# A change to a kernel

A Trainium2 kernel in raw Bass. Each change is traced through the code before it is run; then its result is given, and at the end why.

## The inputs

The reference program's inputs, by name, type and shape:

~~~text
x: float32 [4, 1024, 256]
ctx_768: float32 [4, 64, 192]
L0_xattn_Wq: float32 [256, 256]
L0_xattn_bq: float32 [256]
L0_xattn_Wk: float32 [192, 256]
L0_xattn_bk: float32 [256]
L0_xattn_Wv: float32 [192, 256]
L0_xattn_bv: float32 [256]
L0_ffn_Wg: float32 [8, 256]
L0_ffn_W1: float32 [8, 256, 1024]
L0_ffn_b1: float32 [8, 1024]
L0_ffn_W2: float32 [8, 1024, 256]
L0_ffn_b2: float32 [8, 256]
~~~

## The kernel

This version passes the check below. Parts that the changes do not touch are left out, as marked.

~~~python
from contextlib import ExitStack
import concourse.bass as bass
from concourse import mybir
P = 128
F32 = mybir.dt.float32
F32R = mybir.dt.float32r
BF16 = mybir.dt.bfloat16
I32 = mybir.dt.int32
ALU = mybir.AluOpType
ACT = mybir.ActivationFunctionType
AX = mybir.AxisListType
EPS = 1e-5
# ... lines 13 to 15 left out
def upto(value):
    return max(value, 0) if isinstance(value, int) else value
def xattn_moe(nc, x, ctx_in, Wq, bq, Wk, bk, Wv, bv, Wg, W1, b1, W2, b2, out):
    B, S, D = x.shape
    T = B * S
    KEYS, CD = ctx_in.shape[1:]
    E, _, H = W1.shape
    C = int(round(TOP_K * T * CAP_RATIO / E))
    TILES = T // P
    PAIRS = TILES // 2
    PB = PAIRS // B
    KD = D // P
    HC = H // P
    CR = CD - P
# ... lines 30 to 33 left out
    SLOTS = ST * P
    UNITS = E * UE
# ... lines 36 to 41 stand in the diff
            return stack.enter_context(nc.sbuf_tensor(name, shape, dt))
        def sem(name):
# ... lines 44 to 50 stand in the diff
        zeros = sb("zeros", [P, ROW])
        b1_sb = sb("b1_sb", [E * HC, P])
        b1T = sb("b1T", [P, E * HC])
# ... lines 54 to 64 left out
        def tmp(name, shape, dt=F32):
            return early.enter_context(nc.sbuf_tensor(name, shape, dt))
# ... lines 67 to 71 left out
        before = tmp("before", [P, P], BF16)
        ones_bf = tmp("ones_bf", [P, P], BF16)
        ones = tmp("ones", [P, P])
        mean_w = tmp("mean_w", [P, P])
        minus_half = tmp("minus_half", [P, 2])
# ... lines 77 to 98 stand in the diff
        var1 = tmp("var1", [P, 2, 2])
        rstd1 = tmp("rstd1", [P, 2, 2])
        score = tmp("score", [P, 2, 2, KEYS])
        nmax = tmp("nmax", [P, 2, 2])
        prob = tmp("prob", [P, 2, 2, KEYS])
# ... lines 104 to 110 stand in the diff
        nmean2 = tmp("nmean2", [P, 2, 2])
# ... lines 112 to 123 stand in the diff
        choice = tmp("choice", [P, TOP_K, TILES])
        hot = tmp("hot", [P, TOP_K, TILES, E], BF16)
        rest = tmp("rest", [P, TILES, E])
# ... lines 127 to 146 left out
        h_hi = [sb(f"h_hi{i}", [P, HC, UT * P], F32R) for i in range(2)]
        h_lo = [sb(f"h_lo{i}", [P, HC, UT * P], F32R) for i in range(2)]
# ... lines 149 to 169 stand in the diff
        route = sem("route")
        counts_made = sem("counts_made")
        hot_made, hot_free = sem("hot_made"), sem("hot_free")
        table_made, slots_ready = sem("table_made"), sem("slots_ready")
        w1_in, w2_in = sem("w1_in"), sem("w2_in")
        b2_in = [sem("b2_in0"), sem("b2_in1")]
        w1_hi_made, w1_lo_made, w2_hi_made, w2_lo_made = sem("w1_hi_made"), sem("w1_lo_made"), sem("w2_hi_made"), sem("w2_lo_made")
        rows_in = [sem(f"rows_in{i}") for i in range(3)]
        unit_token_made, gate_copied = sem("unit_token_made"), sem("gate_copied")
        turned, in_hi_made, in_lo_made = sem("turned"), sem("in_hi_made"), sem("in_lo_made")
        up_made, gelu_made, h_hi_made, h_lo_made = sem("up_made"), sem("gelu_made"), sem("h_hi_made"), sem("h_lo_made")
# ... lines 181 to 187 stand in the diff
            if isinstance(i, int):
                return view[i]
            names = "abc"[:len(view.shape) - 1]
            return view[bass.ds(i, 1)].rearrange(f"o {' '.join(names)} -> (o {names[0]}) {' '.join(names[1:])}")
        def cols(ap, start, size):
# ... lines 193 to 204 stand in the diff
                    step(it, u, False)
            for u in range(BODY):
                step(UNITS // BODY - 1, u, True)
# ... lines 208 to 210 left out
            return (UT - 1) * P + tile_rows(u, UT - 1)
        block = stack.enter_context(nc.Block())
# ... lines 213 to 234 stand in the diff
                sp.dma_start(w2_raw[:], one(w2_view, e)).then_inc(w2_in, 16)
# ... lines 236 to 258 stand in the diff
            def step3(it, u, last):
                e = 2 * it + u // UE
                if last and u >= UE:
                    return
                if u % UE == 0:
                    sp.wait_ge(w1_hi_made, 4 * e + 4)
                    sp.wait_ge(w1_lo_made, 4 * e + 4)
                    load_w1(e + 1)
                    sp.wait_ge(w2_hi_made, 4 * e + 4)
                    sp.wait_ge(w2_lo_made, 4 * e + 4)
                    load_w2(e + 1)
                    sp.wait_ge(y_summed, UT * UE * e + 1)
                    load_b2(e + 1, (u // UE + 1) % 2)
            steps_of_part3(sp, step3)
            sp.wait_ge(y_added, 16 * (UT * UNITS + 1))
        @block.gpsimd
        def _(pool):
            n = 0
            def const(ins):
                nonlocal n
# ... lines 279 to 284 stand in the diff
            const(pool.memset(minus_half[:], -0.5))
            const(pool.iota(iota_slot[:], [[1, P]], base=0, channel_multiplier=0, **small))
# ... lines 287 to 292 left out
            pool.wait_ge(zeroed, 4)
            const(pool.affine_select(out=scan_keep[:], in_=scan_keep[:], compare_op=ALU.is_gt, fill=0.0, base=0, pattern=[[0, TOP_K * E], [1, TILES]], channel_multiplier=0))
# ... lines 295 to 300 stand in the diff
                    pool.wait_ge(score_scaled, upto(pair - 1))
                    pool.sem_inc(pool_waits, 1)
# ... lines 303 to 324 stand in the diff
                for b in range(4):
                    pool.wait_ge(w1_hi_made, 4 * e + b + 1)
                    pool.tensor_tensor(w1l[:, b], raw[:, b], w1h[:, b].bitcast(F32), ALU.subtract).then_inc(w1_lo_made, 1)
            def w2_low(e, par):
                w2h, w2l, raw = (a[:].rearrange("p (b c) d -> p b (c d)", b=4) for a in (w2_hi[par], w2_lo[par], w2_raw))
                for b in range(4):
                    pool.wait_ge(w2_hi_made, 4 * e + b + 1)
                    pool.tensor_tensor(w2l[:, b], raw[:, b], w2h[:, b].bitcast(F32), ALU.subtract).then_inc(w2_lo_made, 1)
# ... lines 333 to 336 left out
            def gather(it, u):
                ring, index = u % 3, u % BODY
                unit = BODY * it + u
                pool.tensor_copy(unit_token[:, index], cols(slot_token, UT * unit, UT)).then_inc(unit_token_made, 1)
                pool.wait_ge(unit_token_made, unit + 1)
                pool.sem_inc(pool_waits, 1)
                for j in range(UT):
                    n_rows = tile_rows(u, j)
                    pool.indirect_dma_start(
# ... lines 346 to 356 stand in the diff
            def step3(it, u, last):
# ... lines 358 to 369 left out
                for j in range(UT):
# ... lines 371 to 373 left out
                    pool.sem_inc(pool_waits, 1)
# ... lines 375 to 379 left out
        @block.scalar
        def _(act):
# ... lines 382 to 387 stand in the diff
                    act.wait_ge(pinv_made, upto(pair - 2))
# ... lines 389 to 414 stand in the diff
                act.copy(w1h[:, b], raw[:, b]).then_inc(w1_hi_made, 1)
            def w2_high(e, par, b):
                w2h, raw = (a[:].rearrange("p (b c) d -> p b (c d)", b=4) for a in (w2_hi[par], w2_raw))
                act.copy(w2h[:, b], raw[:, b]).then_inc(w2_hi_made, 1)
# ... lines 419 to 424 left out
            def input_high(it, u):
                unit, N = BODY * it + u, unit_cols(u)
                for k in range(KD):
                    act.wait_ge(turned, unit + 1)
                    act.wait_ge(up_made, upto(HC * (unit - 1) + 1))
                    act.copy(in_hi[u % 2][:, k, 0:N], ps_turn[k][:, 0:N]).then_inc(in_hi_made, 1)
            def gelu(it, u, c):
                unit, N = BODY * it + u, unit_cols(u)
                e, chunk = 2 * it + u // UE, HC * u + c
                n = HC * unit + c
                act.wait_ge(up_made, n + 2)
# ... lines 436 to 442 stand in the diff
            input_high(0, 1)
# ... lines 444 to 462 left out
        def _(dve):
            for begun in (y_summed, y_ready):
                dve.sem_inc(begun, 1)
            dve.memset(zeros[:], 0.0).then_inc(zeroed, 1)
            dve.memset(ones[:], 1.0).then_inc(zeroed, 1)
# ... lines 468 to 470 left out
            dve.memset(mean_w[:], 1.0 / D).then_inc(zeroed, 1)
            dve.memset(gathered[:], 0.0).then_inc(zeroed, 1)
            done = 0
            def prep(ins):
# ... lines 475 to 519 stand in the diff
                    dve.sem_inc(dve_waits, 1)
# ... lines 521 to 570 stand in the diff
                nonlocal n
                n += 1
                ins.then_inc(route, 1)
# ... lines 574 to 580 stand in the diff
                then(dve.tensor_tensor(same[:], left[:], wide(best[:, k]), ALU.is_equal))
                then(dve.tensor_tensor(same[:], same[:], iota_e8[:], ALU.mult))
                then(dve.tensor_reduce(choice[:, k], same[:], AX.X, ALU.min))
# ... lines 584 to 619 left out
            def input_low(it, u):
                unit, N, ring = BODY * it + u, unit_cols(u), u % 3
# ... lines 622 to 645 left out
            def step3(it, u, last):
# ... lines 647 to 654 left out
                for j in range(UT):
                    m, tile = tile_rows(u, j), UT * unit + j
                    dve.wait_ge(down_made, tile + 2)
                    dve.tensor_tensor(y_sum[0:m, j], ps_y[j][0:m, 0:D], b2_wide[0:m, par], ALU.add).then_inc(y_summed, 1)
                    dve.wait_ge(y_summed, tile + 2)
                    dve.tensor_scalar(y_out[0:m, j], y_sum[0:m, j], gate_of[0:m, u % 3, j:j + 1], None, ALU.mult).then_inc(y_ready, 1)
            steps_of_part3(dve, step3)
        @block.tensor
        def _(pe):
# ... lines 664 to 670 stand in the diff
                ins = pe.transpose(bank[0][0:CR, B * KEYS + n * P:B * KEYS + (n + 1) * P], ctx_sb[:, n, P:CD], ident[:])
            ins.then_inc(prep_pe, 1)
            for i in range(KD):
# ... lines 674 to 710 stand in the diff
                    for k in range(KD):
                        for t in range(2):
# ... lines 713 to 761 stand in the diff
            for k in range(TOP_K):
                half = slice(k * E * TILES, (k + 1) * E * TILES)
# ... lines 764 to 774 left out
            def turn(it, u):
                unit, ring = BODY * it + u, u % 3
# ... lines 777 to 783 left out
            def up(it, u):
# ... lines 785 to 790 left out
                for c in range(HC):
                    chunk, cut = HC * u + c, slice(c * P, (c + 1) * P)
                    to = ps_up[chunk % 3][:, 0:N]
# ... lines 794 to 800 left out
            def down(it, u):
# ... lines 802 to 806 left out
                for j in range(UT):
                    m = tile_rows(u, j)
                    to = ps_y[j][0:m, 0:D]
# ... lines 810 to 829 left out
def kernel(**inputs):
# ... lines 831 to 840 left out
    B, S, D = inputs["x"].shape
# ... lines 842 to 845 left out
~~~

## The check

Each version is built for the chip and then run in the instruction-level simulator with its race detector on. The run must end, and the outputs must be finite and agree with the reference within bounds. A version can fail by a data race, a semaphore race, a deadlock, NaN or inf, wrong values, a read of memory that it has not written, or a refusal by the build. The simulator fills memory that was never written with NaN and refuses most reads of bytes that still belong to an earlier tile.

## Change 1, to the kernel above

~~~diff
--- before.py
+++ after.py
@@ -36,6 +36,7 @@
     BODY = 2 * UE
     ROW = D + E
     NT = E * ST
+    KG = KEYS + E
     assert KD == 2 and PB == 4 and ST % UT == 0 and UE == 3 and KEYS == 64 and P < CD <= 2 * P and TILES % 2 == 0
     with ExitStack() as stack:
         def sb(name, shape, dt=F32):
@@ -44,7 +45,7 @@
             return stack.enter_context(nc.semaphore(name))
         rows_dram = nc.dram_tensor("rows_scratch", (T + P, ROW), F32).ap()
         bank = [stack.enter_context(nc.psum_tensor(f"bank{i}", [P, 512], F32)) for i in range(8)]
-        ps_xT, ps_score, ps_pT, ps_att, ps_x2T, ps_logit = bank[0:6]
+        ps_xT, ps_score, ps_pT, ps_att = bank[0], bank[1], bank[2], bank[3:5]
         ps_prefix, ps_total, ps_table = bank[5], bank[6], bank[7]
         ps_up, ps_turn, ps_y = bank[0:3], bank[3:5], bank[5:8]
         ident = sb("ident", [P, P])
@@ -77,22 +78,27 @@
         scan_keep = tmp("scan_keep", [P, TOP_K * E, TILES])
         wq_sb = tmp("wq_sb", [P, KD, D])
         wk_sb = tmp("wk_sb", [P, 2, D])
-        wv_sb = tmp("wv_sb", [P, 2, D])
+        wv_sb = tmp("wv_sb", [P, 2, ROW])
         ctx_sb = tmp("ctx_sb", [P, 2, CD])
         ctxT = tmp("ctxT", [P, 2, B * KEYS])
         bq_sb = tmp("bq_sb", [P, KD])
         bk_sb = tmp("bk_sb", [P, KD])
         bq_wide = tmp("bq_wide", [P, KD, P])
-        bv_sb = tmp("bv_sb", [KEYS, D])
+        bv_col = tmp("bv_col", [P, KD])
+        bv_wide = tmp("bv_wide", [P, KD, KEYS])
+        bv_sb = tmp("bv_sb", [KEYS, ROW])
         wqT = tmp("wqT", [P, KD, D])
+        wvT = tmp("wvT", [P, KD, CD])
         keyT = tmp("keyT", [P, KD, B * KEYS])
         a_raw = tmp("a_raw", [P, KD, B * KEYS])
-        a_sb = tmp("a_sb", [P, KD, B * KEYS])
+        a_sb = tmp("a_sb", [P, KD, B, KG])
         c_sb = tmp("c_sb", [P, B * KEYS])
-        v_sb = tmp("v_sb", [KEYS, B, D])
+        v_sb = tmp("v_sb", [KEYS, B, ROW])
         wg_sb = tmp("wg_sb", [E, D])
+        wg_mean = tmp("wg_mean", [E, 2])
+        wg_mid = tmp("wg_mid", [E, D])
         wgT = tmp("wgT", [P, KD, E])
-        x_sb = tmp("x_sb", [P, 4, 2, D])
+        x_sb = tmp("x_sb", [P, 4, 2, ROW])
         xT = tmp("xT", [P, 2, KD, 2 * P])
         stat1 = tmp("stat1", [P, 2, 2, 6])
         mv1 = tmp("mv1", [P, 2, 2, 2])
@@ -104,7 +110,7 @@
         psum_row = tmp("psum_row", [P, 2, 2])
         pinv = tmp("pinv", [P, 2, 2])
         pT = tmp("pT", [KEYS, 2, 2 * P])
-        x1 = tmp("x1", [P, 2, 2, D])
+        x1 = tmp("x1", [P, 2, 2, ROW])
         stat2 = tmp("stat2", [P, 2, 2, 6])
         mv2 = tmp("mv2", [P, 2, 2, 2])
         var2 = tmp("var2", [P, 2, 2])
@@ -112,12 +118,11 @@
         rstd2 = tmp("rstd2", [P, 2, 2])
         shift2 = tmp("shift2", [P, 2, 2])
         rows = tmp("rows", [P, 4, 2, ROW])
-        x2T = tmp("x2T", [P, 2, KD, 2 * P])
-        gmax = tmp("gmax", [P, 2, 2])
-        gsub = tmp("gsub", [P, 2, 2, E])
-        gexp = tmp("gexp", [P, 2, 2, E])
-        gsum = tmp("gsum", [P, 2, 2])
-        ginv = tmp("ginv", [P, 2, 2])
+        gmax = tmp("gmax", [P, 2, 4])
+        gsub = tmp("gsub", [P, 2, 4, E])
+        gexp = tmp("gexp", [P, 2, 4, E])
+        gsum = tmp("gsum", [P, 2, 4])
+        ginv = tmp("ginv", [P, 2, 4])
         gates = tmp("gates", [P, TILES, E])
         best = tmp("best", [P, TOP_K, TILES])
         same = tmp("same", [P, TILES, E])
@@ -149,21 +154,20 @@
         y_sum = sb("y_sum", [P, UT, D])
         y_out = sb("y_out", [P, UT, D])
         attn_in, b1_in, wg_in = sem("attn_in"), sem("b1_in"), sem("wg_in")
-        pad_stored = sem("pad_stored")
         consts = sem("consts")
         zeroed = sem("zeroed")
         prep_pe, prep_dve = sem("prep_pe"), sem("prep_dve")
         pool_waits, act_waits, dve_waits, pe_waits = sem("pool_waits"), sem("act_waits"), sem("dve_waits"), sem("pe_waits")
         x_in = [sem(f"x_in{i}") for i in range(4)]
         xT_made, xT_copied, scores_made, scores_read = sem("xT_made"), sem("xT_copied"), sem("scores_made"), sem("scores_read")
+        xg_copied = sem("xg_copied")
         stats1_made, mv1_made, var1_made, rstd1_made = sem("stats1_made"), sem("mv1_made"), sem("var1_made"), sem("rstd1_made")
         score_scaled = sem("score_scaled")
         probs_made, pT_made, pT_copied, att_made = sem("probs_made"), sem("pT_made"), sem("pT_copied"), sem("att_made")
         pinv_made, x1_made, stats2_made, mv2_made = sem("pinv_made"), sem("x1_made"), sem("stats2_made"), sem("mv2_made")
         var2_made, rstd2_made, shift2_made, rows_made = sem("var2_made"), sem("rstd2_made"), sem("shift2_made"), sem("rows_made")
         x1_stored = [sem(f"x1_stored{i}") for i in range(2)]
-        rows_stored = [sem(f"rows_stored{i}") for i in range(4)]
-        x2T_made, x2T_copied, logits_made = sem("x2T_made"), sem("x2T_copied"), sem("logits_made")
+        rows_stored = [sem(f"rows_stored{i}") for i in range(2)]
         gmax_made, gsub_made, gexp_made, gsum_made, ginv_made, gates_made, rows_gated = (
             sem("gmax_made"), sem("gsub_made"), sem("gexp_made"), sem("gsum_made"), sem("ginv_made"),
             sem("gates_made"), sem("rows_gated"))
@@ -181,7 +185,7 @@
         down_made, y_summed, y_ready, y_added = sem("down_made"), sem("y_summed"), sem("y_ready"), sem("y_added")
         x_pairs = x.rearrange("b s d -> (b s) d").rearrange("(n t p) d -> n p t d", t=2, p=P)
         out_pairs = out[0:T, :].rearrange("(n t p) d -> n p t d", t=2, p=P)
-        rows_pairs = rows_dram[0:T, :].rearrange("(n t p) d -> n p t d", t=2, p=P)
+        rows_batches = rows_dram[0:T, :].rearrange("(n t p) d -> n p t d", t=4, p=P)
         w1_view = W1.rearrange("e (k p) h -> e p k h", p=P)
         w2_view = W2.rearrange("e (c p) d -> e p c d", p=P)
         def one(view, i):
@@ -193,12 +197,16 @@
             return ap[:, start:start + size] if isinstance(start, int) else ap[:, bass.ds(start, size)]
         def steps_of_part1(eng, step):
             for s in range(PB):
-                step(0, s, [s - lag >= 0 for lag in range(4)])
+                step(0, s, [s - lag >= 0 for lag in range(5)])
             with eng.Fori(1, PAIRS // PB) as it:
                 for j in range(PB):
-                    step(it, j, [True] * 4)
-            for s in range(PAIRS, PAIRS + 3):
-                step(PAIRS // PB, s - PAIRS, [s - lag < PAIRS for lag in range(4)])
+                    step(it, j, [True] * 5)
+            for s in range(PAIRS, PAIRS + PB):
+                step(PAIRS // PB, s - PAIRS, [s - lag < PAIRS for lag in range(5)])
+        def gates_due(it, j):
+            return j % 2 == 1 and not (isinstance(it, int) and it == 0)
+        def gate_batch(it, j):
+            return 2 * it + (j - 3) // 2
         def steps_of_part3(eng, step):
             with eng.Fori(0, UNITS // BODY - 1) as it:
                 for u in range(BODY):
@@ -213,22 +221,24 @@
         @block.sync
         def _(sp):
             def load_x(pair, ring):
-                sp.dma_start(x_sb[:, ring], one(x_pairs, pair)).then_inc(x_in[ring], 16)
+                sp.dma_start(x_sb[:, ring, :, 0:D], one(x_pairs, pair)).then_inc(x_in[ring], 16)
             sp.dma_start(ctx_sb[:], ctx_in.rearrange("b k c -> (b k) c").rearrange("(n p) c -> p n c", p=P)).then_inc(attn_in, 16)
             for w, t in ((Wk, wk_sb), (Wv, wv_sb)):
-                sp.dma_start(t[:, 0, :], w[0:P, :]).then_inc(attn_in, 16)
-                sp.dma_start(t[0:CR, 1, :], w[P:CD, :]).then_inc(attn_in, 16)
+                sp.dma_start(t[:, 0, 0:D], w[0:P, :]).then_inc(attn_in, 16)
+                sp.dma_start(t[0:CR, 1, 0:D], w[P:CD, :]).then_inc(attn_in, 16)
             sp.dma_start(wq_sb[:], Wq.rearrange("(k p) h -> p k h", p=P)).then_inc(attn_in, 16)
             with nc.allow_non_contiguous_dma(reason="two columns of 128 biases"):
                 sp.dma_start(bq_sb[:], bq.rearrange("(k p) -> p k", p=P)).then_inc(attn_in, 16)
                 sp.dma_start(bk_sb[:], bk.rearrange("(k p) -> p k", p=P)).then_inc(attn_in, 16)
-            sp.dma_start(bv_sb[:], bv.rearrange("(o d) -> o d", o=1).to_broadcast([KEYS, D])).then_inc(attn_in, 16)
+                sp.dma_start(bv_col[:], bv.rearrange("(k p) -> p k", p=P)).then_inc(attn_in, 16)
+            sp.dma_start(bv_sb[:, 0:D], bv.rearrange("(o d) -> o d", o=1).to_broadcast([KEYS, D])).then_inc(attn_in, 16)
+            sp.dma_start(wg_sb[:], Wg).then_inc(wg_in, 16)
             load_x(0, 0)
-            load_x(1, 1)
-            sp.dma_start(wg_sb[:], Wg).then_inc(wg_in, 16)
             sp.dma_start(b1_sb[:], b1.rearrange("e (c p) -> (e c) p", p=P)).then_inc(b1_in, 16)
             sp.wait_ge(zeroed, 1)
-            sp.dma_start(rows_dram[T:T + P, :], zeros[:]).then_inc(pad_stored, 16)
+            quarter = P // 4
+            for i, stored in enumerate(x1_stored + rows_stored):
+                sp.dma_start(rows_dram[T + i * quarter:T + (i + 1) * quarter, :], zeros[0:quarter, :]).then_inc(stored, 16)
             def load_w1(e):
                 sp.dma_start(w1_raw[:], one(w1_view, e)).then_inc(w1_in, 16)
             def load_w2(e):
@@ -236,23 +246,14 @@
             def load_b2(e, ring):
                 sp.dma_start(b2_wide[:, ring], (b2[e:e + 1] if isinstance(e, int) else b2[bass.ds(e, 1)]).to_broadcast([P, D])).then_inc(b2_in[ring], 16)
             def step1(it, j, on):
-                ahead = j + 2
-                if on[0] and not (isinstance(it, int) and 4 * it + ahead >= PAIRS):
-                    sp.wait_ge(x1_made, upto(4 * it + ahead - 3))
-                    load_x(4 * it + ahead, ahead % 4)
-                if on[1]:
-                    sp.wait_ge(x1_made, 4 * it + j)
-                    sp.dma_start(one(out_pairs, 4 * it + j - 1), x1[:, (j - 1) % 2]).then_inc(x1_stored[(j - 1) % 2], 16)
-                if on[3]:
-                    sp.wait_ge(rows_gated, upto(4 * it + j - 2))
-                    sp.dma_start(one(rows_pairs, 4 * it + j - 3), rows[:, (j - 3) % 4]).then_inc(rows_stored[(j - 3) % 4], 16)
-            for s in range(PB):
-                step1(0, s, [s - lag >= 0 for lag in range(4)])
-            with sp.Fori(1, PAIRS // PB - 1) as it:
-                for j in range(PB):
-                    step1(it, j, [True] * 4)
-            for s in range(PAIRS - PB, PAIRS + 3):
-                step1(s // PB, s % PB, [s - lag < PAIRS for lag in range(4)])
+                pair = 4 * it + j
+                if on[0] and not (isinstance(it, int) and pair == 0):
+                    sp.wait_ge(x1_made, upto(pair - 3))
+                    load_x(pair, j)
+                if on[4]:
+                    sp.wait_ge(x1_made, pair - 3)
+                    sp.dma_start(one(out_pairs, pair - 4), x1[:, j % 2, :, 0:D]).then_inc(x1_stored[j % 2], 16)
+            steps_of_part1(sp, step1)
             load_w1(0)
             load_w2(0)
             load_b2(0, 0)
@@ -279,6 +280,7 @@
                 n += 1
                 ins.then_inc(consts, 1)
             small = dict(allow_small_or_imprecise_dtypes=True)
+            pool.sem_inc(rows_made, 1)
             pool.wait_ge(zeroed, 2)
             pool.dma_start(out[T:T + P, :], zeros[:, 0:D]).then_inc(y_added, 16)
             const(pool.affine_select(out=ident[:], in_=ones[:], compare_op=ALU.is_equal, fill=0.0, base=0, pattern=[[-1, P]], channel_multiplier=1))
@@ -295,6 +297,22 @@
             pool.wait_ge(consts, n)
             def step1(it, j, on):
                 pair = 4 * it + j
+                if on[3]:
+                    r, ring = (j - 3) % 2, (j - 3) % 4
+                    pool.wait_ge(mv2_made, pair - 2)
+                    pool.sem_inc(pool_waits, 1)
+                    pool.tensor_scalar(var2[:, r], mv2[:, r, :, 1], 1.0, EPS, ALU.mult, ALU.add)
+                    pool.tensor_scalar(nmean2[:, r], mv2[:, r, :, 0], -1.0, 0.0, ALU.mult, ALU.add).then_inc(var2_made, 1)
+                    pool.wait_ge(var2_made, pair - 2)
+                    pool.tensor_tensor(rstd2[:, r], var2[:, r], minus_half[:], ALU.pow).then_inc(rstd2_made, 1)
+                    pool.wait_ge(rstd2_made, pair - 2)
+                    pool.tensor_tensor(shift2[:, r], nmean2[:, r], rstd2[:, r], ALU.mult).then_inc(shift2_made, 1)
+                    pool.wait_ge(shift2_made, pair - 2)
+                    pool.wait_ge(rows_stored[ring // 2], 16 * (it + (j - 3) // 4 + 1))
+                    pool.sem_inc(pool_waits, 1)
+                    for t in range(2):
+                        ins = pool.tensor_scalar(rows[:, ring, t], x1[:, r, t], rstd2[:, r, t:t + 1], shift2[:, r, t:t + 1], ALU.mult, ALU.add)
+                    ins.then_inc(rows_made, 1)
                 if on[0]:
                     r = j % 2
                     pool.wait_ge(mv1_made, pair + 1)
@@ -303,22 +321,6 @@
                     pool.tensor_scalar(var1[:, r], mv1[:, r, :, 1], 1.0, EPS, ALU.mult, ALU.add).then_inc(var1_made, 1)
                     pool.wait_ge(var1_made, pair + 1)
                     pool.tensor_tensor(rstd1[:, r], var1[:, r], minus_half[:], ALU.pow).then_inc(rstd1_made, 1)
-                if on[1]:
-                    r, ring = (j - 1) % 2, (j - 1) % 4
-                    pool.wait_ge(mv2_made, pair)
-                    pool.sem_inc(pool_waits, 1)
-                    pool.tensor_scalar(var2[:, r], mv2[:, r, :, 1], 1.0, EPS, ALU.mult, ALU.add)
-                    pool.tensor_scalar(nmean2[:, r], mv2[:, r, :, 0], -1.0, 0.0, ALU.mult, ALU.add).then_inc(var2_made, 1)
-                    pool.wait_ge(var2_made, pair)
-                    pool.tensor_tensor(rstd2[:, r], var2[:, r], minus_half[:], ALU.pow).then_inc(rstd2_made, 1)
-                    pool.wait_ge(rstd2_made, pair)
-                    pool.tensor_tensor(shift2[:, r], nmean2[:, r], rstd2[:, r], ALU.mult).then_inc(shift2_made, 1)
-                    pool.wait_ge(shift2_made, pair)
-                    pool.wait_ge(rows_stored[ring], upto(16 * (it + (j - 1) // 4)))
-                    pool.sem_inc(pool_waits, 1)
-                    for t in range(2):
-                        ins = pool.tensor_scalar(rows[:, ring, t, 0:D], x1[:, r, t], rstd2[:, r, t:t + 1], shift2[:, r, t:t + 1], ALU.mult, ALU.add)
-                    ins.then_inc(rows_made, 1)
             steps_of_part1(pool, step1)
             def w1_low(e, par):
                 w1h, w1l, raw = (a[:].rearrange("p k (b h) -> p (k b) h", b=2) for a in (w1_hi[par], w1_lo[par], w1_raw))
@@ -346,11 +348,10 @@
                         gathered[0:n_rows, ring, j, :], None, rows_dram[:, :],
                         bass.IndirectOffsetOnAxis(ap=unit_token[0:n_rows, index, j:j + 1], axis=0),
                     ).then_inc(rows_in[ring], 16)
-            for ring in range(4):
-                pool.wait_ge(rows_stored[ring], 16 * PAIRS // 4)
             for ring in range(2):
-                pool.wait_ge(x1_stored[ring], 16 * PAIRS // 2)
-            pool.wait_ge(pad_stored, 16)
+                pool.wait_ge(rows_stored[ring], 16 * (PAIRS // 4 + 1))
+            for ring in range(2):
+                pool.wait_ge(x1_stored[ring], 16 * (PAIRS // 2 + 1))
             pool.wait_ge(slots_ready, 1)
             for u in range(3):
                 gather(0, u)
@@ -382,6 +383,14 @@
             def step1(it, j, on):
                 pair = 4 * it + j
                 if on[1]:
+                    act.wait_ge(scores_made, pair)
+                    act.copy(x_sb[:, (j - 1) % 4, :, D:ROW], ps_score[:, 0:2 * KG].rearrange("p (t c) -> p t c", t=2)[:, :, KEYS:KG]).then_inc(xg_copied, 1)
+                if on[2]:
+                    r = j % 2
+                    act.wait_ge(pT_made, upto(pair - 1))
+                    act.wait_ge(att_made, upto(pair - 3))
+                    act.copy(pT[:, r], ps_pT[0:KEYS, 0:2 * P]).then_inc(pT_copied, 1)
+                if on[1]:
                     r = (j - 1) % 2
                     act.wait_ge(score_scaled, pair)
                     act.wait_ge(pT_made, upto(pair - 2))
@@ -389,26 +398,17 @@
                     for t in range(2):
                         ins = act.activation(prob[:, r, t], score[:, r, t], ACT.Exp, bias=nmax[:, r, t:t + 1], accum_out=psum_row[:, r, t:t + 1])
                     ins.then_inc(probs_made, 1)
-                if on[3]:
-                    r = (j - 3) % 2
-                    act.wait_ge(gsub_made, upto(pair - 2))
-                    act.wait_ge(gates_made, upto(pair - 4))
-                    act.activation(gexp[:, r], gsub[:, r], ACT.Exp).then_inc(gexp_made, 1)
+                if gates_due(it, j):
+                    act.wait_ge(gsub_made, gate_batch(it, j))
+                    act.activation(gexp[:, j // 2], gsub[:, j // 2], ACT.Exp).then_inc(gexp_made, 1)
                 if on[0]:
                     r = j % 2
                     act.wait_ge(xT_made, pair + 1)
                     act.wait_ge(scores_made, upto(pair - 1))
                     act.copy(xT[:, r], ps_xT[:].rearrange("p (k t) -> p k t", k=KD)).then_inc(xT_copied, 1)
-                if on[1]:
-                    r = (j - 1) % 2
-                    act.wait_ge(pT_made, pair)
-                    act.wait_ge(att_made, upto(pair - 2))
-                    act.copy(pT[:, r], ps_pT[0:KEYS, 0:2 * P]).then_inc(pT_copied, 1)
-                if on[2]:
-                    r = (j - 2) % 2
-                    act.wait_ge(x2T_made, upto(pair - 1))
-                    act.wait_ge(logits_made, upto(pair - 3))
-                    act.copy(x2T[:, r], ps_x2T[:].rearrange("p (k t) -> p k t", k=KD)).then_inc(x2T_copied, 1)
+                if gates_due(it, j):
+                    act.wait_ge(rows_gated, gate_batch(it, j))
+                    act.dma_start(one(rows_batches, gate_batch(it, j) - 1), rows[:, j - 1:j + 1].rearrange("p n t d -> p (n t) d")).then_inc(rows_stored[j // 2], 16)
             steps_of_part1(act, step1)
             def w1_high(e, par, b):
                 w1h, raw = (a[:].rearrange("p k (b h) -> p (k b) h", b=2) for a in (w1_hi[par], w1_raw))
@@ -436,7 +436,7 @@
                 act.wait_ge(h_lo_made, upto(n - 2))
                 act.sem_inc(act_waits, 1)
                 act.activation(h_f32[:, chunk % 3, 0:N], ps_up[chunk % 3][:, 0:N], ACT.Gelu, bias=cols(b1T, HC * e + c, 1)).then_inc(gelu_made, 1)
-            act.wait_ge(prep_dve, 12)
+            act.wait_ge(prep_dve, 16)
             input_high(0, 0)
             for c in range(HC):
                 gelu(0, 0, c)
@@ -475,45 +475,98 @@
                 nonlocal done
                 done += 1
                 ins.then_inc(prep_dve, 1)
-            dve.wait_ge(attn_in, 16 * 9)
+            dve.wait_ge(attn_in, 16 * 10)
             dve.wait_ge(zeroed, 7)
             for k in range(KD):
                 prep(dve.tensor_scalar(bq_wide[:, k, :], ones[:], bq_sb[:, k:k + 1], None, ALU.mult))
+            for k in range(KD):
+                prep(dve.tensor_scalar(bv_wide[:, k, :], ones[:, 0:KEYS], bv_col[:, k:k + 1], None, ALU.mult))
             dve.wait_ge(prep_pe, 1)
             prep(dve.tensor_copy(ctxT[:, 0, :], bank[0][:, 0:B * KEYS]))
             prep(dve.tensor_copy(ctxT[0:CR, 1, :], bank[0][0:CR, B * KEYS:2 * B * KEYS]))
             dve.wait_ge(prep_pe, 2)
             prep(dve.tensor_copy(wqT[:], bank[1][:].rearrange("p (k i) -> p k i", k=KD)))
             dve.wait_ge(prep_pe, 3)
+            prep(dve.tensor_copy(wvT[:], bank[3][:, 0:KD * CD].rearrange("p (k i) -> p k i", k=KD)))
+            dve.wait_ge(wg_in, 16)
+            prep(dve.tensor_reduce(wg_mean[:, 0:1], wg_sb[:], AX.X, ALU.add))
+            dve.wait_ge(prep_dve, 9)
+            prep(dve.tensor_scalar(wg_mean[:, 1:2], wg_mean[:, 0:1], 1.0 / D, None, ALU.mult))
+            dve.wait_ge(prep_dve, 10)
+            prep(dve.tensor_scalar(wg_mid[:], wg_sb[:], wg_mean[:, 1:2], None, ALU.subtract))
+            dve.wait_ge(prep_pe, 4)
             for k in range(KD):
                 prep(dve.tensor_scalar(keyT[:, k], bank[2][:, k * D:(k + 1) * D], bk_sb[:, k:k + 1], float(D) ** -0.5, ALU.add, ALU.mult))
-            dve.wait_ge(prep_pe, 4)
-            prep(dve.tensor_tensor(v_sb[:, 0:2], bank[3][0:KEYS].rearrange("p (b d) -> p b d", b=2), bv_sb[:].rearrange("p (o d) -> p o d", o=1).to_broadcast([KEYS, 2, D]), ALU.add))
-            prep(dve.tensor_tensor(v_sb[:, 2:4], bank[4][0:KEYS].rearrange("p (b d) -> p b d", b=2), bv_sb[:].rearrange("p (o d) -> p o d", o=1).to_broadcast([KEYS, 2, D]), ALU.add))
             dve.wait_ge(prep_pe, 5)
+            prep(dve.tensor_copy(b1T[:], bank[0][:, 0:E * HC]))
+            g_ps = bank[0][:, E * HC:E * HC + KD * E]
+            prep(dve.tensor_copy(wgT[:], g_ps.rearrange("p (k e) -> p k e", k=KD)))
+            prep(dve.tensor_copy(a_sb[:, :, :, KEYS:KG], g_ps.rearrange("p (k o e) -> p k o e", k=KD, o=1).to_broadcast([P, KD, B, E])))
+            dve.wait_ge(prep_pe, 6)
             prep(dve.tensor_copy(a_raw[:], bank[5][:].rearrange("p (k i) -> p k i", k=KD)))
             prep(dve.tensor_copy(c_sb[:], bank[6][:, 0:B * KEYS]))
-            dve.wait_ge(prep_pe, 6)
-            prep(dve.tensor_copy(b1T[:], bank[0][:, 0:E * HC]))
-            prep(dve.tensor_copy(wgT[:], bank[0][:, E * HC:E * HC + KD * E].rearrange("p (k e) -> p k e", k=KD)))
             dve.wait_ge(prep_pe, 7)
-            dve.wait_ge(prep_dve, 10)
-            prep(dve.tensor_tensor(a_sb[:], a_raw[:], bank[7][:, 0:D].rearrange("p (o i) -> p o i", o=1).to_broadcast([P, KD, D]), ALU.subtract))
-            dve.wait_ge(prep_dve, 14)
+            prep(dve.tensor_copy(wv_sb[:, 0, D:ROW], bank[4][:, 0:E]))
+            prep(dve.tensor_copy(wv_sb[0:CR, 1, D:ROW], bank[4][0:CR, E:2 * E]))
+            prep(dve.tensor_copy(bv_sb[:, D:ROW], bank[4][0:KEYS, 2 * E:3 * E]))
+            dve.wait_ge(prep_pe, 8)
+            dve.wait_ge(prep_dve, 17)
+            for k in range(KD):
+                prep(dve.tensor_tensor(a_sb[:, k, :, 0:KEYS], a_raw[:, k].rearrange("p (b i) -> p b i", b=B), bank[7][:, 0:B * KEYS].rearrange("p (b i) -> p b i", b=B), ALU.subtract))
+            def values():
+                dve.wait_ge(prep_pe, 9)
+                dve.wait_ge(prep_dve, 21)
+                for b in range(B):
+                    prep(dve.tensor_tensor(v_sb[:, b], bank[(5, 6, 7, 3)[b]][0:KEYS, 0:ROW], bv_sb[:], ALU.add))
             def step1(it, j, on):
                 pair = 4 * it + j
                 if on[3]:
-                    r = (j - 3) % 2
-                    logits = ps_logit[:, 0:2 * E].rearrange("p (t e) -> p t e", t=2)
-                    dve.wait_ge(logits_made, upto(pair - 2))
+                    r, ring = (j - 3) % 2, (j - 3) % 4
+                    dve.wait_ge(att_made, pair - 2)
+                    dve.wait_ge(xg_copied, pair - 2)
+                    dve.wait_ge(pinv_made, pair - 2)
+                    dve.wait_ge(x1_stored[r], 16 * (2 * it + (j - 3) // 2 + 1))
+                    dve.wait_ge(rows_made, upto(pair - 3))
+                    for t in range(2):
+                        ins = dve.scalar_tensor_tensor(out=x1[:, r, t], in0=ps_att[t][:, 0:ROW], scalar=pinv[:, r, t:t + 1],
+                                                       in1=x_sb[:, ring, t], op0=ALU.mult, op1=ALU.add)
+                    ins.then_inc(x1_made, 1)
+                    dve.wait_ge(x1_made, pair - 2)
+                    for t in range(2):
+                        ins = dve.bn_stats(stat2[:, r, t], x1[:, r, t, 0:D])
+                    ins.then_inc(stats2_made, 1)
+                    dve.wait_ge(stats2_made, pair - 2)
+                    dve.sem_inc(dve_waits, 1)
+                    for t in range(2):
+                        ins = dve.bn_aggr(mv2[:, r, t], stat2[:, r, t])
+                    ins.then_inc(mv2_made, 1)
+                if gates_due(it, j):
+                    r, batch = j // 2, gate_batch(it, j)
+                    logits = rows[:, j - 1:j + 1, :, D:ROW].rearrange("p n t e -> p (n t) e")
+                    dve.wait_ge(rows_made, pair - 2)
                     dve.tensor_reduce(gmax[:, r], logits, AX.X, ALU.max).then_inc(gmax_made, 1)
-                    dve.wait_ge(gmax_made, upto(pair - 2))
-                    dve.tensor_tensor(gsub[:, r], logits, gmax[:, r].rearrange("p (t o) -> p t o", o=1).to_broadcast([P, 2, E]), ALU.subtract).then_inc(gsub_made, 1)
+                    dve.wait_ge(gmax_made, batch)
+                    dve.tensor_tensor(gsub[:, r], logits, gmax[:, r].rearrange("p (t o) -> p t o", o=1).to_broadcast([P, 4, E]), ALU.subtract).then_inc(gsub_made, 1)
+                if on[2]:
+                    r = j % 2
+                    dve.wait_ge(probs_made, upto(pair - 1))
+                    dve.reciprocal(pinv[:, r], psum_row[:, r]).then_inc(pinv_made, 1)
+                if on[1]:
+                    r, start = (j - 1) % 2, KEYS * it + KEYS * ((j - 1) // 4)
+                    dve.wait_ge(scores_made, pair)
+                    dve.wait_ge(rstd1_made, pair)
+                    dve.wait_ge(probs_made, upto(pair - 2))
+                    for t in range(2):
+                        ins = dve.scalar_tensor_tensor(out=score[:, r, t], in0=ps_score[:, t * KG:t * KG + KEYS], scalar=rstd1[:, r, t:t + 1],
+                                                       in1=cols(c_sb, start, KEYS), op0=ALU.mult, op1=ALU.add)
+                    ins.then_inc(scores_read, 1)
+                    dve.wait_ge(scores_read, pair)
+                    dve.tensor_reduce(nmax[:, r], score[:, r], AX.X, ALU.max, negate=True).then_inc(score_scaled, 1)
                 if on[0]:
                     r, ring = j % 2, j % 4
                     dve.wait_ge(x_in[ring], 16 * (it + 1))
                     for t in range(2):
-                        ins = dve.bn_stats(stat1[:, r, t], x_sb[:, ring, t])
+                        ins = dve.bn_stats(stat1[:, r, t], x_sb[:, ring, t, 0:D])
                     ins.then_inc(stats1_made, 1)
                     dve.wait_ge(stats1_made, pair + 1)
                     dve.wait_ge(var1_made, upto(pair - 1))
@@ -521,50 +574,20 @@
                     for t in range(2):
                         ins = dve.bn_aggr(mv1[:, r, t], stat1[:, r, t])
                     ins.then_inc(mv1_made, 1)
-                if on[3]:
-                    r, ring = (j - 3) % 2, (j - 3) % 4
-                    dve.wait_ge(gexp_made, upto(pair - 2))
+                if gates_due(it, j):
+                    r, batch = j // 2, gate_batch(it, j)
+                    dve.wait_ge(gexp_made, batch)
                     dve.tensor_reduce(gsum[:, r], gexp[:, r], AX.X, ALU.add).then_inc(gsum_made, 1)
-                    dve.wait_ge(gsum_made, upto(pair - 2))
+                    dve.wait_ge(gsum_made, batch)
                     dve.reciprocal(ginv[:, r], gsum[:, r]).then_inc(ginv_made, 1)
-                    dve.wait_ge(ginv_made, upto(pair - 2))
-                    to = gates[:, 2 * (pair - 3):2 * (pair - 3) + 2, :] if isinstance(it, int) else gates[:, bass.ds(2 * (pair - 3), 2), :]
-                    inv = ginv[:, r].rearrange("p (t o) -> p t o", o=1).to_broadcast([P, 2, E])
+                    dve.wait_ge(ginv_made, batch)
+                    first = 4 * (batch - 1)
+                    to = gates[:, first:first + 4, :] if isinstance(it, int) else gates[:, bass.ds(first, 4), :]
+                    inv = ginv[:, r].rearrange("p (t o) -> p t o", o=1).to_broadcast([P, 4, E])
+                    dve.tensor_tensor(rows[:, j - 1:j + 1, :, D:ROW].rearrange("p n t e -> p (n t) e"), gexp[:, r], inv, ALU.mult).then_inc(rows_gated, 1)
                     dve.tensor_tensor(to, gexp[:, r], inv, ALU.mult).then_inc(gates_made, 1)
-                    dve.tensor_tensor(rows[:, ring, :, D:ROW], gexp[:, r], inv, ALU.mult).then_inc(rows_gated, 1)
-                if on[0]:
-                    r = j % 2
-                    dve.wait_ge(scores_made, pair + 1)
-                    dve.wait_ge(rstd1_made, pair + 1)
-                    dve.wait_ge(probs_made, upto(pair - 1))
-                    bias = cols(c_sb, KEYS * it, KEYS)
-                    for t in range(2):
-                        ins = dve.scalar_tensor_tensor(out=score[:, r, t], in0=ps_score[:, t * KEYS:(t + 1) * KEYS], scalar=rstd1[:, r, t:t + 1],
-                                                       in1=bias, op0=ALU.mult, op1=ALU.add)
-                    ins.then_inc(scores_read, 1)
-                    dve.wait_ge(scores_read, pair + 1)
-                    dve.tensor_reduce(nmax[:, r], score[:, r], AX.X, ALU.max, negate=True).then_inc(score_scaled, 1)
-                if on[1]:
-                    r, ring = (j - 1) % 2, (j - 1) % 4
-                    dve.wait_ge(probs_made, pair)
-                    dve.reciprocal(pinv[:, r], psum_row[:, r]).then_inc(pinv_made, 1)
-                    dve.wait_ge(pinv_made, pair)
-                    dve.wait_ge(att_made, pair)
-                    dve.wait_ge(x1_stored[r], upto(16 * (2 * it + (j - 1) // 2)))
-                    dve.wait_ge(rows_made, upto(pair - 2))
-                    for t in range(2):
-                        ins = dve.scalar_tensor_tensor(out=x1[:, r, t], in0=ps_att[:, t * D:(t + 1) * D], scalar=pinv[:, r, t:t + 1],
-                                                       in1=x_sb[:, ring, t], op0=ALU.mult, op1=ALU.add)
-                    ins.then_inc(x1_made, 1)
-                    dve.wait_ge(x1_made, pair)
-                    for t in range(2):
-                        ins = dve.bn_stats(stat2[:, r, t], x1[:, r, t])
-                    ins.then_inc(stats2_made, 1)
-                    dve.wait_ge(stats2_made, pair)
-                    dve.sem_inc(dve_waits, 1)
-                    for t in range(2):
-                        ins = dve.bn_aggr(mv2[:, r, t], stat2[:, r, t])
-                    ins.then_inc(mv2_made, 1)
+                if isinstance(it, int) and it == 0 and j == 1:
+                    values()
             steps_of_part1(dve, step1)
             n = 0
             def then(ins):
@@ -574,7 +597,7 @@
                 dve.wait_ge(route, n)
             def wide(ap):
                 return ap.rearrange("p (t o) -> p t o", o=1).to_broadcast([P, TILES, E])
-            dve.wait_ge(rows_gated, PAIRS)
+            dve.wait_ge(gates_made, PAIRS // 2)
             left = gates
             for k in range(TOP_K):
                 then(dve.tensor_reduce(best[:, k], left[:], AX.X, ALU.max))
@@ -664,7 +687,7 @@
             for begun in (up_made, down_made):
                 pe.sem_inc(begun, 1)
             pe.sem_inc(hot_free, 4)
-            pe.wait_ge(attn_in, 16 * 9)
+            pe.wait_ge(attn_in, 16 * 10)
             pe.wait_ge(consts, 1)
             for n in range(2):
                 pe.transpose(bank[0][:, n * P:(n + 1) * P], ctx_sb[:, n, 0:P], ident[:])
@@ -674,37 +697,68 @@
                 for h in range(KD):
                     ins = pe.transpose(bank[1][:, h * D + i * P:h * D + (i + 1) * P], wq_sb[:, i, h * P:(h + 1) * P], ident[:])
             ins.then_inc(prep_pe, 1)
-            pe.wait_ge(prep_dve, 4)
+            for h in range(KD):
+                pe.transpose(bank[3][:, h * CD:h * CD + P], wv_sb[:, 0, h * P:(h + 1) * P], ident[:])
+                ins = pe.transpose(bank[3][:, h * CD + P:(h + 1) * CD], wv_sb[0:CR, 1, h * P:(h + 1) * P], ident[0:CR, 0:CR])
+            ins.then_inc(prep_pe, 1)
+            pe.wait_ge(prep_dve, 6)
             for h in range(KD):
                 to = bank[2][:, h * D:h * D + B * KEYS]
                 pe.matmul(to, wk_sb[:, 0, h * P:(h + 1) * P], ctxT[:, 0, :], start=True, stop=False)
                 ins = pe.matmul(to, wk_sb[0:CR, 1, h * P:(h + 1) * P], ctxT[0:CR, 1, :], start=False, stop=True)
             ins.then_inc(prep_pe, 1)
-            for b in range(B):
-                to = bank[3 + b // 2][0:KEYS, (b % 2) * D:(b % 2 + 1) * D]
-                pe.matmul(to, ctxT[:, 0, b * KEYS:(b + 1) * KEYS], wv_sb[:, 0, :], start=True, stop=False)
-                ins = pe.matmul(to, ctxT[0:CR, 1, b * KEYS:(b + 1) * KEYS], wv_sb[0:CR, 1, :], start=False, stop=True)
+            pe.wait_ge(b1_in, 16)
+            pe.wait_ge(prep_dve, 11)
+            pe.transpose(bank[0][:, 0:E * HC], b1_sb[:], ident[0:E * HC, 0:E * HC])
+            for k in range(KD):
+                ins = pe.transpose(bank[0][:, E * HC + k * E:E * HC + (k + 1) * E], wg_mid[:, k * P:(k + 1) * P], ident[0:E, 0:E])
             ins.then_inc(prep_pe, 1)
-            pe.wait_ge(prep_dve, 7)
+            pe.wait_ge(prep_dve, 13)
             for i in range(KD):
                 for h in range(KD):
                     pe.matmul(bank[5][:, i * D:(i + 1) * D], wqT[:, h, i * P:(i + 1) * P], keyT[:, h, :], start=(h == 0), stop=(h == KD - 1))
             for h in range(KD):
                 ins = pe.matmul(bank[6][:, 0:B * KEYS], bq_wide[:, h, :], keyT[:, h, :], start=(h == 0), stop=(h == KD - 1))
             ins.then_inc(prep_pe, 1)
-            pe.wait_ge(b1_in, 16)
-            pe.wait_ge(wg_in, 16)
-            pe.transpose(bank[0][:, 0:E * HC], b1_sb[:], ident[0:E * HC, 0:E * HC])
+            pe.wait_ge(prep_dve, 15)
+            for h in range(KD):
+                pe.matmul(bank[4][:, 0:E], wvT[:, h, 0:P], wgT[:, h, :], start=(h == 0), stop=(h == KD - 1))
+            for h in range(KD):
+                pe.matmul(bank[4][0:CR, E:2 * E], wvT[:, h, P:CD], wgT[:, h, :], start=(h == 0), stop=(h == KD - 1))
+            for h in range(KD):
+                ins = pe.matmul(bank[4][0:KEYS, 2 * E:3 * E], bv_wide[:, h, :], wgT[:, h, :], start=(h == 0), stop=(h == KD - 1))
+            ins.then_inc(prep_pe, 1)
+            pe.wait_ge(prep_dve, 17)
             for k in range(KD):
-                ins = pe.transpose(bank[0][:, E * HC + k * E:E * HC + (k + 1) * E], wg_sb[:, k * P:(k + 1) * P], ident[0:E, 0:E])
+                ins = pe.matmul(bank[7][:, 0:B * KEYS], mean_w[:], a_raw[:, k, :], start=(k == 0), stop=(k == KD - 1))
             ins.then_inc(prep_pe, 1)
-            pe.wait_ge(prep_dve, 10)
-            for k in range(KD):
-                ins = pe.matmul(bank[7][:, 0:D], mean_w[:], a_raw[:, k, :], start=(k == 0), stop=(k == KD - 1))
-            ins.then_inc(prep_pe, 1)
-            pe.wait_ge(prep_dve, 14)
+            def values():
+                pe.wait_ge(prep_dve, 23)
+                for b in range(B):
+                    to = bank[(5, 6, 7, 3)[b]][0:KEYS, 0:ROW]
+                    pe.matmul(to, ctxT[:, 0, b * KEYS:(b + 1) * KEYS], wv_sb[:, 0, :], start=True, stop=False)
+                    ins = pe.matmul(to, ctxT[0:CR, 1, b * KEYS:(b + 1) * KEYS], wv_sb[0:CR, 1, :], start=False, stop=True)
+                ins.then_inc(prep_pe, 1)
             def step1(it, j, on):
                 pair = 4 * it + j
+                if on[1]:
+                    r, start = (j - 1) % 2, KG * it + KG * ((j - 1) // 4)
+                    pe.wait_ge(xT_copied, pair)
+                    pe.wait_ge(scores_read, upto(pair - 1))
+                    pe.wait_ge(xg_copied, upto(pair - 1))
+                    for t in range(2):
+                        for k in range(KD):
+                            ins = pe.matmul(ps_score[:, t * KG:(t + 1) * KG], xT[:, r, k, t * P:(t + 1) * P],
+                                            cols(a_sb[:, k].rearrange("p b c -> p (b c)"), start, KG), start=(k == 0), stop=(k == KD - 1))
+                    ins.then_inc(scores_made, 1)
+                if on[2]:
+                    r = j % 2
+                    pe.wait_ge(probs_made, upto(pair - 1))
+                    pe.wait_ge(pT_copied, upto(pair - 2))
+                    pe.sem_inc(pe_waits, 1)
+                    for t in range(2):
+                        ins = pe.transpose(ps_pT[0:KEYS, t * P:(t + 1) * P], prob[:, r, t], ident[:])
+                    ins.then_inc(pT_made, 1)
                 if on[0]:
                     pe.wait_ge(x_in[j % 4], 16 * (it + 1))
                     pe.wait_ge(xT_copied, pair)
@@ -713,49 +767,21 @@
                             at = k * 2 * P + t * P
                             ins = pe.transpose(ps_xT[:, at:at + P], x_sb[:, j % 4, t, k * P:(k + 1) * P], ident[:])
                     ins.then_inc(xT_made, 1)
-                if on[1]:
-                    r = (j - 1) % 2
-                    pe.wait_ge(probs_made, pair)
+                    if isinstance(it, int) and it == 0 and j == 1:
+                        values()
+                if on[2]:
+                    r = j % 2
+                    batch = it + (j - 2) // 4
+                    v = v_sb[:, batch] if isinstance(batch, int) else v_sb[:, bass.ds(batch, 1)].rearrange("p o d -> p (o d)")
+                    if isinstance(it, int) and it == 0 and j == 2:
+                        pe.wait_ge(prep_dve, 27)
                     pe.wait_ge(pT_copied, upto(pair - 1))
+                    pe.wait_ge(x1_made, upto(pair - 2))
                     pe.sem_inc(pe_waits, 1)
                     for t in range(2):
-                        ins = pe.transpose(ps_pT[0:KEYS, t * P:(t + 1) * P], prob[:, r, t], ident[:])
-                    ins.then_inc(pT_made, 1)
-                if on[0]:
-                    r = j % 2
-                    pe.wait_ge(xT_copied, pair + 1)
-                    pe.wait_ge(scores_read, pair)
-                    for t in range(2):
-                        for k in range(KD):
-                            ins = pe.matmul(ps_score[:, t * KEYS:(t + 1) * KEYS], xT[:, r, k, t * P:(t + 1) * P],
-                                            cols(a_sb[:, k], KEYS * it, KEYS), start=(k == 0), stop=(k == KD - 1))
-                    ins.then_inc(scores_made, 1)
-                if on[1]:
-                    r = (j - 1) % 2
-                    batch = it + (j - 1) // 4
-                    v = v_sb[:, batch] if isinstance(batch, int) else v_sb[:, bass.ds(batch, 1)].rearrange("p o d -> p (o d)")
-                    pe.wait_ge(pT_copied, pair)
-                    pe.wait_ge(x1_made, upto(pair - 1))
-                    pe.sem_inc(pe_waits, 1)
-                    for t in range(2):
-                        ins = pe.matmul(ps_att[:, t * D:(t + 1) * D], pT[:, r, t * P:(t + 1) * P], v, start=True, stop=True)
+                        ins = pe.matmul(ps_att[t][:, 0:ROW], pT[:, r, t * P:(t + 1) * P], v, start=True, stop=True)
                     ins.then_inc(att_made, 1)
-                if on[2]:
-                    r, ring = (j - 2) % 2, (j - 2) % 4
-                    pe.wait_ge(rows_made, upto(pair - 1))
-                    pe.wait_ge(x2T_copied, upto(pair - 2))
-                    for k in range(KD):
-                        for t in range(2):
-                            at = k * 2 * P + t * P
-                            ins = pe.transpose(ps_x2T[:, at:at + P], rows[:, ring, t, k * P:(k + 1) * P], ident[:])
-                    ins.then_inc(x2T_made, 1)
-                    pe.wait_ge(x2T_copied, upto(pair - 1))
-                    pe.wait_ge(gsub_made, upto(pair - 2))
-                    for t in range(2):
-                        for k in range(KD):
-                            ins = pe.matmul(ps_logit[:, t * E:(t + 1) * E], x2T[:, r, k, t * P:(t + 1) * P], wgT[:, k, :],
-                                            start=(k == 0), stop=(k == KD - 1))
-                    ins.then_inc(logits_made, 1)
+            pe.wait_ge(prep_dve, 23)
             steps_of_part1(pe, step1)
             pe.wait_ge(route, 11)
             moving = hot[:].rearrange("p k t e -> p k e t")
~~~

### Trace

1. The diff, in order.
   - KG = KEYS + E = 72 if E = 8, which the name `iota_e8` suggests. `ps_att` becomes banks 3 and 4; `ps_x2T` and `ps_logit` go.
   - `wv_sb`, `bv_sb`, `v_sb`, `x_sb` and `x1` widen to ROW. `a_sb` widens to KG. `bv_col`, `bv_wide`, `wvT`, `wg_mean` and `wg_mid` are new, and the gate buffers hold four tiles.
   - `pad_stored`, the x2T/logits semaphores and two `rows_stored` go; `xg_copied` comes.
   - `steps_of_part1` takes five lags; `gates_due` and `gate_batch` are new.
   - SP splits the pad store over four semaphores and loads x one step at a time. Pool makes rows at lag 3. ACT copies router columns out of `ps_score` and stores rows.
   - DVE and PE preparation is recounted, `values()` moves into step 1, and the step orders change.

2. Preparation counts on DVE: bq_wide 1-2, bv_wide 3-4, ctxT 5-6, wqT 7, wvT 8, wg_mean 9-10, wg_mid 11, keyT 12-13, b1T 14, wgT 15, router columns of a_sb 16, a_raw 17, c_sb 18, wv_sb and bv_sb tails 19-21, a_sb 22-23, v_sb 24-27. PE waits 6 (ctxT), 11 (wg_mid), 13 (keyT), 15 (wgT), 17 (a_raw), 23 and 27 each cover what they feed. ACT's `act.wait_ge(prep_dve, 16)` covers b1T at 14. `attn_in` receives 1+2+2+1+3+1 = 10 DMAs, matching `16 * 10`.

3. `prep_pe`: ctx 1, Wq 2, Wv 3, key 4, b1/Wg 5, a_raw/c 6, bank 4 is 7, the mean is 8, values 9. DVE waits in that order. Does a bank get overwritten early? Bank 0 is rewritten after count 11 (ctxT read at 6). `values()` writes banks 5, 6, 7 and 3 after 23, past reads 17, 18, 23 and 8. Attention writes bank 3 only after 27. Bank 4's reads end at 21. These close.

4. Shapes and values. Bank 3 takes KD*CD, at most 512 columns. Bank 4's three groups finish one after another, so a later start does not break an open sum. A ROW of 264 fp32 fits a bank. `wg_mid` has its row mean removed, so rstd times x1·wg_mid is the normalized logit. The Pool's `shift2` adds the same constant to all E columns, which softmax cancels. x1's router columns come from x·wg_mid plus attention through the extended v, bias included. The arithmetic holds.

5. c_sb is count 18, while DVE itself waited only for 17 before step 1. Is its read there ordered? The read follows `dve.wait_ge(scores_made, pair)`, and PE scores come after `pe.wait_ge(prep_dve, 23)`. Ordered.

6. Ring semaphores, with s the step and 16 pairs as the example. At s=3 DVE waits x1_stored[0] at 16: the pad quarter. At s=5, pair 2 waits `16 * (2 * it + (j - 3) // 2 + 1)` = 32: pad plus pair 0. At s=18, pair 15 waits 128: pad plus seven odd pairs. Pool's rows wait is 16 for pairs 0-3 and 32 for pairs 4-7. The pad and the first store share a semaphore, but that store follows x1 or rows, which already waited for the pad. Final values 16*9 and 16*5 match.

7. rows_made starts at 1 through `pool.sem_inc(rows_made, 1)`. At s=5, `rows_made` at 3 means pairs 0 and 1; the gate batch is 1 on slots 0:2. At s=7 it is 5, pairs 0-3, batch 2 on slots 2:4. At s=19 batch 8 covers pairs 14 and 15. For x1 reuse, `upto(pair - 3)` at s=5 is 2: pair 0's rows are done before pair 2 overwrites its slot. Correct.

8. The removed waits. ACT no longer waits for `gates_made` before reusing gexp. The slot returns two batches later, when ACT waits for `gsub_made`, raised by a later DVE instruction. VectorE is strict FIFO and the next operation starts after the pipe empties, so the gates read is over. The old SP waits on `rows_gated` move to ACT, before its DMA. Whether `w1_raw` overlays early buffers stands in left-out lines.

9. Deadlock, step s. PE scores s-1 need ACT's xT copy from s-1. PE transposes prob s-2 after ACT's exp from s-1. PE attention s-2 needs x1 of s-3, which DVE makes first in step s from PE's attention of s-1. Pool at s waits for DVE's mv2 at s. Rows for pair 4 at s=7 need ACT's store from s=5. SP loads x of pair s after x1 of s-4, done at s-1. In step 1 DVE's `values()` comes after its scores, and PE reaches its own without it. No cycle.

10. The new reader of `ps_score`. ACT does `act.wait_ge(scores_made, pair)` and then copies `ps_score[:, 0:2 * KG]`, columns KEYS:KG, into `x_sb`. DVE does `dve.wait_ge(scores_made, pair)`, then waits on `rstd1_made` and `probs_made`, and reads `ps_score[:, t * KG:t * KG + KEYS]`. Does either wait order one read against the other? At s=1 both are released by `scores_made` = 1; rstd1 of pair 0 comes from Pool's step 0 and needs nothing from the ACT copy; `upto(-1)` is 0. At s=6, `probs_made` at 4 is pair 3, two steps older. DVE waits on `xg_copied` only for x1 at lag 3, and ACT waits on `score_scaled` only after its copy. Nothing orders the two reads.

11. Is that harmless, as reads of disjoint columns? Both lie in bank 1, all 128 partitions. The Trainium skill's page "PSUM — Partial Sum Buffer" states that two engines on the same bank and quadrant at once raise `PSUM_COLLISION`, ScalarE reads against VectorE reads included, disjoint columns too, with no arbitration. The printed part 1 before the change gave every bank one reading engine, so this pattern is new. PE's overwrite is safe: it waits for both `scores_read` and `xg_copied`.

12. Remaining places. `x_sb` router columns are written after the slot's reload, itself behind x1 of four pairs earlier. ps_pT and xT keep their copy waits. Part 3 banks follow `route` 11, which follows every x1. New SBUF is roughly offset by dropping the 4 KiB `x2T`.

13. Weighing. Counts, rings, slots and arithmetic close. One fault stands: unordered ACT and DVE reads of bank 1 each step, both released by the same semaphore, a PSUM bank conflict. The doubt is whether the detector reports two reads of different columns; if it does not, nothing else found would stop this version. The forecast is a bank conflict on `ps_score`, held with moderate confidence.

Verdict before the run: it fails with a data race (chance of passing: 47 in 100).

### Result

The version failed with a data race.

~~~text
PsumBankConflict: PSUM bank conflict (core 0): DVE READ(bank1) and the earlier Activation READ(bank1) both use PSUM bank 1, partitions 0-31, and nothing orders them: the earlier instruction is Activation instruction #2 and engine DVE is only synchronized with Activation instructions through #1.
Prior Instruction I-1058 : ACT TensorCopy wait:S[scores_made]>=1 out=[dt.float32@x_sb_set+256:[[2112, 128], [264, 2], [1, 8]]] in=[dt.float32@bank1_set+64:[[512, 128], [72, 2], [1, 8]]]  update:S[xg_copied]++1
Current Instruction I-2146 : DVE TensorScalarPtr wait:S[probs_made]>=0 out=[dt.float32@score_set:[[256, 128], [1, 64]]] in=[dt.float32@bank1_set:[[512, 128], [1, 64]], dt.float32@rstd1_set:[[4, 128], [1, 1]], dt.float32@c_sb_set:[[256, 128], [1, 64]]] op0=AluOpType.mult reverse0=False op1=AluOpType.add reverse1=False apply_transpose=False is_tensor_scalar_addr=False is_scalar_tensor_tensor=True is_tensor_tensor_scan=False negate_second_output=False 
~~~

## Trying a fix

Steps 10 and 11 found this fault: ACT's router copy I-1058 and DVE's score read I-2146 both use bank 1. The score read needs a wait for `xg_copied` at `pair`; the present wait, `pair - 2`, guards only x1. DVE is the place because ACT copies first in its step.

~~~diff
--- before.py
+++ after.py
@@ -555,4 +555,5 @@
                     r, start = (j - 1) % 2, KEYS * it + KEYS * ((j - 1) // 4)
                     dve.wait_ge(scores_made, pair)
+                    dve.wait_ge(xg_copied, pair)
                     dve.wait_ge(rstd1_made, pair)
                     dve.wait_ge(probs_made, upto(pair - 2))
~~~

At s=1 the score read waits for copy 1. The next copy waits for scores of a later pair, which PE makes only after `scores_read`, so the opposite order is closed too. ACT enters step s needing only DVE results from step s-1, so the new wait closes no cycle. The remaining risk is a second fault that the first hid: gate buffer reuse, shared ring counts, or space in left-out lines. Chance of passing: 80 in 100.

The patched version passed the check.

The run confirms that ordering DVE's score read behind ACT's router copy satisfies the check; it was not run on a chip. The patch cures the fault. It gives up only what the bank forbids, the two reads at once, though at even steps the score read also stands behind the rows DMA that ACT issues at the end of the odd step before. The older wait for `xg_copied` at `pair - 2` is now implied.

## Why change 1 failed

The deciding rule comes from the Trainium skill's PSUM page and the message: two engines on one bank and quadrant need an order, even for two reads of disjoint columns. Here both reads have the same release, and the ACT copy waits for no DVE increment of its own pair.

Before the change DVE was the only reader of `ps_score`, so on that bank, in part 1, its read had to be ordered only against PE.

On a chip, the page says overlapping reads mostly return wrong data and raise `PSUM_COLLISION`; how often these two overlap was not run. In the passing kernel DVE was the bank's only reader in part 1.

The trace in hindsight. The forecast was right, by the real cause. Steps 10 and 11 decided it. Step 8 has one false reason: "the next operation starts after the pipe empties" is too strong, since the VectorE page says a next operation that is not held starts earlier. Its wait on a later DVE increment, two batches on, still stands. The recounts of preparation, ring semaphores, rows and gate batches agree with the patched version's pass. The message prints the 72 of step 1, which was inferred from `iota_e8`. The result settles the doubt of step 13: the checker does report reads of different columns. Step 8's `w1_raw` question rests on left-out lines; the patched version's run reported nothing there.

To carry over. When a change lets another engine read or write a PSUM bank on the same 32-partition quadrant, check that its accesses are ordered against those of every other engine there, reads of other columns included, and not only each reader after the matmul and before the next overwrite.
